# A change to a kernel

A Trainium2 kernel in raw Bass. Each change is traced through the code before it is run; then its result is given, and at the end why.

## The inputs

From the reference program:

~~~python
kernel_name = 'mk_adaln_attn_ffn_d1_seqx_r4_2db937'
~~~

The reference program's inputs, by name, type and shape:

~~~text
x: float32 [32, 64, 1024]
cond_128: float32 [32, 128]
fside_S_0: float32 [64]
L0_cond_W0: float32 [128, 128]
L0_cond_b0: float32 [128]
L0_cond_W1: float32 [128, 128]
L0_cond_b1: float32 [128]
L0_cond_W2: float32 [128, 8]
L0_cond_b2: float32 [8]
L0_cond_weight: float32 [8, 64, 64, 1]
L0_cond_bias_k: float32 [8, 64]
L0_attn_w_attn: float32 [3072, 1024]
L0_attn_w_proj: float32 [1024, 1024]
L0_attn_adapter_wte: float32 [10, 1024]
L0_attn_gating: float32 [1]
L0_cond2_weight: float32 [64, 16, 9]
L0_cond2_c_weight: float32 [64, 128]
L0_ffn_W_base: float32 [1024, 1024]
L0_ffn_b_base: float32 [1024]
L0_ffn_W_router: float32 [8, 1024]
L0_ffn_A: float32 [8, 16, 1024]
L0_ffn_B: float32 [8, 1024, 16]
~~~

## The kernel

This version passes the check below. Parts that the changes do not touch are left out, as marked.

~~~python
from contextlib import ExitStack
import numpy as np
import concourse.bass as bass
from concourse import mybir
F32 = mybir.dt.float32
F32R = mybir.dt.float32r
U32 = mybir.dt.uint32
ALU = mybir.AluOpType
ACT = mybir.ActivationFunctionType
AX = mybir.AxisListType.X
ds = bass.ds
P = 128
NB, NC, L = 32, 64, 1024
TOK = NB * NC
HD = 32
GH = P // HD
NG = L // P
UT = 512
NU = TOK // UT
UB = UT // NC
UP = UB // 2
KC = L // P
NP = NB // 2
NA = 10
NE, RANK = 8, 16
# ... lines 26 to 28 left out
KW = 2 * NC + 2 * NA
PH = 8
CONV = NC // CG
NF = L + NE * RANK + NE
HALF, KH = L // 2, KC // 2
NJ = NP // 2
NPROD = 7
A11, S1, A22, S2, A12, S4, S3, A21 = range(8)
WEIGHT_SLOT = (0, 3, 4, 5, 1, 2, 6)
B11, B21, B22, T1, T4, T2, T3 = range(NPROD)
NPREP, PREP = 16, HALF // 2
HIDDEN = NE * RANK + NE
# ... lines 41 to 44 left out
Q_, K_, V_ = 0, 1, 2
# ... lines 46 to 48 left out
def wait(eng, sem, value):
    if not isinstance(value, int) or value > 0:
        eng.wait_ge(sem, value)
def split_passes(hi_l, lo_l, hi_r, lo_r):
    return ((hi_l, hi_r), (hi_l, lo_r), (lo_l, hi_r))
class Space:
    def __init__(self, nc, prefix, at):
        self.nc, self.prefix, self.at = nc, prefix, at
# ... lines 57 to 63 left out
def mixing(nc, ctx, d, psum, z, z_f, z_raw, ctx_dram, aggb_dram, first_weights, places):
    wst, whi, wlo, whi_f, w_first, w_hi, w_lo = first_weights
    tiny_at, small_at, aggT_at, x_at, aggb_at = places
    bank = [psum[:, 512 * i:512 * (i + 1)] for i in range(8)]
    small_bank, turned_bank, agg_psum = bank[7], bank[3], bank[5:7]
    def sem(name):
        return ctx.enter_context(nc.semaphore(name))
    sb = Space(nc, "m", tiny_at).take
# ... lines 72 to 77 left out
    ident = sb("ident", [NB, NB])
# ... lines 79 to 83 left out
    sb = Space(nc, "m", small_at).take
# ... lines 85 to 92 left out
    NX = len(x_at)
# ... lines 94 to 117 left out
    x_in = [sem(f"m_x_in{j}") for j in range(NX)]
# ... lines 119 to 134 left out
        def load_x(sp, i):
            if i >= NX:
                sp.wait_ge(z_mm, i - NX + 1)
            sp.dma_start(xbuf[i % NX][:], d["x"][2 * i:2 * i + 2].rearrange("b c l -> (b c) l")).then_inc(x_in[i % NX], 16)
# ... lines 139 to 225 left out
    class Vector:
# ... lines 227 to 260 left out
        def weight_lo(dve, x):
            dve.wait_ge(w_hi[x], 1)
            dve.tensor_tensor(wlo[:, :, x, :], wst[:, :, x, :], whi_f[:, :, x, :], ALU.subtract).then_inc(w_lo[x], 1)
        def add(dve, i):
# ... lines 265 to 267 left out
            if i % 2 == 0:
                dve.tensor_tensor(raw_place(i), psum[:, 0:1024].rearrange("p (c t) -> p c t", t=P),
                                  bias.broadcast_to([P, KC, P]), ALU.add).then_inc(z_sum, 1)
            else:
                for half in range(2):
                    add = dve.tensor_tensor(raw_place(i)[:, 4 * half:4 * half + 4, :],
                                            slot_bank(i, half).rearrange("p (c t) -> p c t", t=P),
                                            bias.broadcast_to([P, 4, P]), ALU.add)
                add.then_inc(z_sum, 1)
        def low(dve, i):
            dve.wait_ge(z_hi, i + 1)
            dve.tensor_tensor(z_place(z, i, 1), raw_place(i), z_place(z_f, i, 0), ALU.subtract).then_inc(z_lo, 1)
# ... lines 280 to 286 stand in the diff
        def sem(name):
            return ctx.enter_context(nc.semaphore(name))
        Z = 2 * KC * UT * 4
        FORM = 2 * KH * HALF * 4
        def at(name, place, shape, dt=F32):
            return Space(nc, "f", place).take(name, shape, dt)
# ... lines 293 to 295 left out
        wform = [at(f"wform{i}", place, [P, 2, KH, HALF], F32R)
                 for i, place in enumerate([zbase + FORM * i for i in (0, 1, 2, 3, 6, 7)] + [wide_at])]
        PART = KH * P * 4
        act_hi = [at(f"act_hi{f}", acts_at + 2 * PART * f, [P, KH, P], F32R) for f in range(8)]
        act_lo = [at(f"act_lo{f}", acts_at + 2 * PART * f + PART, [P, KH, P], F32R) for f in range(8)]
        act_sum = [at(f"act_sum{f}", acts_at + 2 * PART * f + PART, [P, KH, P]) for f in range(8)]
        raw = at("raw", staged_at, [P, 2, KC, P])
        xt = [at("xt0", staged_at + 4 * PART, [P, L]), at("xt1", acts_at + 2 * PART * A21, [P, L])]
        s1 = at("s1", spare_at, [P, HALF])
# ... lines 305 to 308 left out
        prep_lo = at("prep_lo", staged_at, [P, NPROD, PREP], F32R)
        prep_hi = at("prep_hi", staged_at + NPROD * PREP * 4, [P, 5, PREP], F32R)
        adapters_at = zbase + NU * Z + 3 * KC * 3 * P * 4
# ... lines 312 to 314 left out
        prep_hi_two = adapters.take("prep_hi_two", [P, 2, PREP], F32R)
        both = Space(nc, "", adapters.at)
        ident = both.take("ident", [P, P])
# ... lines 318 to 322 left out
        sb = attn.take
# ... lines 324 to 351 left out
        pairs = Space(nc, "f", both.at)
        sb = pairs.take
        x1 = sb("x1", [P, 2, L])
        xn = sb("xn", [P, 2, L])
# ... lines 356 to 367 stand in the diff
        we = sb("we", [P, 2, 3, NE])
        hw = at("hw", staged_at + 4 * PART, [P, 2, P])
        hwThi = at("hwThi", staged_at + 4 * PART + 2 * P * 4, [P, 2, P], F32R)
        hwTlo = at("hwTlo", staged_at + 4 * PART + 4 * P * 4, [P, 2, P], F32R)
        assert attn.at <= nc.sbuf_usable_end and pairs.at <= nc.sbuf_usable_end
        bS, bY, bQ, bK, bV = bank[0:4], bank[4], bank[5], bank[6], bank[7]
        bAT, bPT, bAD = bS[0], bS[1:3], bS[3]
        SW = 2 * P
        score_slots = psum[:, 0:2 * UP * SW].rearrange("p (j c) -> p j c", c=SW)
        AKT, AVS = 2 * P, 3 * P
# ... lines 378 to 384 stand in the diff
        wte_lo = sem("a_wte_lo")
        mm_done = {Q_: sem("a_q_mm"), K_: sem("a_k_mm"), V_: sem("a_v_mm")}
# ... lines 387 to 391 left out
        v_tr = sem("a_v_tr")
# ... lines 393 to 409 left out
        aprobs = sem("a_aprobs")
# ... lines 411 to 422 left out
        y_copied = sem("a_y_copied")
# ... lines 424 to 426 left out
        edges = sem("f_edges")
        prep_in = sem("f_prep_in")
# ... lines 429 to 435 stand in the diff
        wh_lo = sem("f_wh_lo")
        lora_in = sem("f_lora_in")
# ... lines 438 to 442 left out
        x_in = [sem(f"f_x_in{t}") for t in range(2)]
# ... lines 444 to 446 left out
        prod = sem("f_prod")
        s1_set = sem("f_s1")
        v2_set = sem("f_v2")
        u22_set = sem("f_u22")
        u21_set = sem("f_u21")
        w12_set = sem("f_w12")
        row1_set = sem("f_row1")
# ... lines 454 to 464 stand in the diff
        hw_tr = sem("f_hw_tr")
        hwT_hi = sem("f_hwT_hi")
        hwT_set = sem("f_hwT_set")
        lora_mm = sem("f_lora_mm")
        stored = [sem(f"f_stored{t}") for t in range(2)]
# ... lines 470 to 487 left out
        def prep_at(n):
            g, u = n // NU, n % NU
            if n == NG * NU - 2:
                return NPREP - 1
            return 2 * g + u - 1 if n > 0 and u < 2 else None
        def prep_part(k):
            return k // 8, k % 8 // 2, k % 2
        def plain(f):
            t, half = {A11: (0, 0), A12: (0, 1), A21: (1, 0), A22: (1, 1)}[f]
            return raw[:, t, KH * half:KH * (half + 1), :]
        def ffn(G):
            return G >= NJ
# ... lines 500 to 509 left out
        def x_of(G, t):
            return xn[:, t, :] if ffn(G) else xt[t][:]
        @block.sync
        def _(sp):
            mix_sync.begin(sp)
            mix_sync.load_x(sp, 4)
            for dst, src in ((wte, "wteT"), (cosT, "cos"), (sinT, "sin"), (mask, "mask"), (ident, "ident"),
                             (gate, "gate"), (asel, "asel"), (amask, "amask"), (afold, "afold"), (alow, "alow")):
                sp.dma_start(dst[:], d[src]).then_inc(consts, 16)
# ... lines 519 to 521 left out
            sp.wait_ge(z_mm, NP)
            for dst, src in ((iota, "iota"), (bbase, "bbase"), (toep, "toep")):
                sp.dma_start(dst[:], d[src]).then_inc(fconsts, 16)
            def store_y(g, u):
                sp.wait_ge(y_copied, NU * g + u + 1)
                sp.dma_start(y_dram[u * UP:(u + 1) * UP, :, ds(g, 1), :].rearrange("i p a t -> p i (a t)"),
                             ysb[:].rearrange("p (i t) -> p i t", i=UP)).then_inc(y_out, 16)
            def load_prep(k, first_use):
                if first_use:
                    for x in (Q_, K_, V_):
                        sp.wait_ge(w_lo[x], k // 2 + 1 if k == 0 else (k + 1) // 2 + 1)
                gemm, c, h = prep_part(k)
                for r, (s0, s1, ds_) in enumerate(((B11, T1, 3), (B21, B22, 1))):
                    rows = (d["wprojT"][c + KH * r] if gemm == 0 else d["wffnT"][c + KH * r])[:, 0:L]
# ... lines 536 to 579 stand in the diff
            def unit_step(g, u):
                n = NU * g + u
                if n and prep_at(n - 1) is not None:
                    store_prep(prep_at(n - 1))
                if prep_at(n) is not None:
# ... lines 585 to 595 stand in the diff
                if t == 0:
                    sp.wait_ge(row1_set, 2 * G + 2)
                else:
                    sp.wait_ge(row2_set, G + 1)
# ... lines 600 to 608 stand in the diff
                wait(sp, conv_mm, 2 * (p - 1) if p >= 2 else 0)
                for f in range(PH):
                    q, u = (f - TAPS // 2) % PH, int(f < TAPS // 2)
                    sp.dma_start(x8[p % 2][CG * f:CG * (f + 1), :, u:u + L // PH],
                                 x1_dram[p].rearrange("(g c) (q m) -> c g q m", c=CG, q=PH)[:, :, q, :]
                                 ).then_inc(x8_in[p % 2], 16)
            def store_out(G, t):
                row_ready(G, t)
                p = 2 * (G - NJ) + t
# ... lines 618 to 626 stand in the diff
                    put_aside(G - 1, 0)
                    put_aside(G - 1, 1)
                load_y(G + 1)
                load_x(G + 1, 1)
# ... lines 631 to 640 stand in the diff
            def turn_group():
# ... lines 642 to 674 stand in the diff
            turn_group()
# ... lines 676 to 678 left out
            sp.wait_ge(y_out, 16 * NG * NU)
            for t in range(2):
                sp.wait_ge(stored[t], 16 * NJ)
        @block.gpsimd
        def _(pool):
# ... lines 684 to 687 left out
            pool.memset(aprob[:].bitcast(F32), 0.0).then_inc(cleared, 1)
# ... lines 689 to 706 stand in the diff
        def _(pe):
            mix_tensor.begin(pe)
            def attend_scores(m, groups):
# ... lines 710 to 716 left out
                for s in range(UP):
                    for b in range(2):
                        for t in range(2):
                            heads = slice(2 * HD * t, 2 * HD * (t + 1))
                            at = (s % 2) * SW
                            mm = pe.matmul(bS[2 * t + s // 2][NC * b:NC * b + NC, at:at + KW],
# ... lines 723 to 726 left out
            def attend_transposes(m):
                pe.wait_ge(aprobs, 2 * m + 2)
                for i in range(UP):
                    tr = pe.transpose(bAT[:, i * P:(i + 1) * P], aprob[:, i, :].bitcast(F32),
# ... lines 731 to 733 left out
                for t, dst in enumerate(bPT):
                    pe.wait_ge(probs, 2 * m + t + 1)
                    for j in range(4):
                        tr = pe.transpose(dst[:, j * P:(j + 1) * P],
                                          prob[t][:, 2 * j:2 * j + 2, :].rearrange("p h k -> p (h k)"), ident[:])
                    tr.then_inc(p_tr, 1)
            def attend_values(m, groups):
# ... lines 741 to 747 left out
                for s in range(UP):
                    for b in range(2):
                        for hp in range(2):
                            mm = pe.matmul(y[2 * HD * hp:2 * HD * (hp + 1), (2 * s + b) * NC:(2 * s + b + 1) * NC],
# ... lines 752 to 758 left out
            def project_chunk(x, dst, g, u, c):
# ... lines 760 to 763 left out
                for i, (w, zs) in enumerate(split_passes(whi, wlo, z[:, u, 0, c, :], z[:, u, 1, c, :])):
                    mm = pe.matmul(dst, w[:, c, x, :], zs,
# ... lines 766 to 776 left out
            def project_adapter(g, n):
# ... lines 778 to 780 left out
                for c in range(KC):
                    for i, w in enumerate((whi, wlo)):
                        mm = pe.matmul(bAD[:, 0:2 * P], wte2[:, c * 2 * NA:c * 2 * NA + P],
# ... lines 784 to 807 left out
            def product(G, i):
# ... lines 809 to 825 left out
                for c in range(KH):
                    for n, (a, w) in enumerate(split_passes(act_hi[i], act_lo[i], 0, 1)):
                        mm = pe.matmul(prod_bank[i][:], a[:, c, :], wform[i][:, w, c, :],
                                       start=(i < 4 and c == 0 and n == 0), stop=(c == KH - 1 and n == 2),
                                       skip_group_check=True)
                mm.then_inc(prod, 1)
            def convolve(p):
# ... lines 833 to 837 left out
                for b in range(2):
                    for g in range(CONV):
                        for j in range(2):
                            o = 512 * b + P * g
                            mm = pe.matmul(bConv[:, o:o + P], x8[p % 2][:, CONV * b + g, j:j + P], toep[:, g, j, :],
                                           start=(j == 0), stop=(j == 1))
                    mm.then_inc(conv_mm, 1)
            def hidden(G):
# ... lines 846 to 869 stand in the diff
                    mm = pe.matmul(dst[:], h[:, t, :], w[:, part, :], start=False, stop=True, skip_group_check=True)
                mm.then_inc(lora_mm, 1)
# ... lines 872 to 931 left out
        def _(act):
# ... lines 933 to 944 left out
            def split_hi(x, g, n):
# ... lines 946 to 949 left out
                act.activation(whi[:, :, x, :], wst[:, :, x, :], ACT.Copy).then_inc(w_hi[x], 1)
# ... lines 951 to 956 left out
            def attend_copies(m):
                act.wait_ge(a_tr, m + 1)
                wait(act, y_mm, m)
                act.activation(aT[:], bAT[:], ACT.Copy).then_inc(aT_copied, 1)
                for t, src in enumerate(bPT):
                    act.wait_ge(p_tr, 2 * m + t + 1)
                    act.activation(pT[t][:].rearrange("p s q -> p (s q)"), src[:], ACT.Copy).then_inc(pT_copied, 1)
            def y_copy(m):
                act.wait_ge(y_mm, m + 1)
                wait(act, y_out, 16 * m)
# ... lines 967 to 973 stand in the diff
                act.activation(prep_hi_two[:], prep_raw[:, 5:7, :], ACT.Copy).then_inc(prep_hi_set, 1)
            def high(G, f):
                if f == A21:
                    act.wait_ge(v2_set, NJ)
                    wait(act, hidden_mm, G - NJ)
                elif G:
                    act.wait_ge(prod, NPROD * (G - 1) + f + 1)
                if f in (S1, S2, S4, S3):
                    act.wait_ge(act_summed, 4 * G + 1 + (S1, S2, S4, S3).index(f))
                    src = act_sum[f][:]
                else:
                    if ffn(G):
                        act.wait_ge(conv_set, 4 * (G - NJ) + (2 if f in (A11, A12) else 4))
                    else:
                        act.wait_ge(y_in, 16 * (G + 1))
                    src = plain(f)
                act.activation(act_hi[f][:], src, ACT.Copy).then_inc(act_hi_set, 1)
            def first_share(G):
                act.wait_ge(prod, NPROD * G + 1)
                wait(act, v2_set, G)
                act.activation(s1[:], bA[:], ACT.Copy).then_inc(s1_set, 1)
# ... lines 995 to 1000 stand in the diff
                if att:
# ... lines 1002 to 1013 left out
                if u == 0:
                    act.wait_ge(akv_mm, g + 1)
                    wait(act, ak_tr, g)
                    act.activation(akv[:], bAD[0:2 * NA, 0:2 * P], ACT.Copy).then_inc(akv_copied, 1)
# ... lines 1018 to 1023 left out
                if u == 0:
                    act.wait_ge(ak_tr, g + 1)
                    wait(act, scores, 2 * n)
                    for h in range(GH):
                        at = 2 * NC + h % 2 * NA
# ... lines 1029 to 1064 left out
            next_forms(1)
            def group(G):
# ... lines 1067 to 1084 stand in the diff
                group(G)
        @block.vector
        def _(dve):
            mix_vector.begin(dve)
            mix_vector.add(dve, 0)
# ... lines 1090 to 1123 left out
            def attend_softmax(m):
# ... lines 1125 to 1153 left out
                dve.tensor_reduce(astat[:, 1, :], atmp[:], AX, ALU.add).then_inc(asum, 1)
# ... lines 1155 to 1163 left out
                flat = atmp[:].rearrange("p (t i h) a -> p t i (h a)", t=2, i=UP)
                dve.tensor_copy(parts[:, 0], flat).then_inc(aprob_hi, 1)
# ... lines 1166 to 1172 stand in the diff
                    wait(dve, prep_sum, done)
                    dve.tensor_tensor(part[:, dst, :], part[:, a, :], part[:, b, :], ALU.subtract).then_inc(prep_sum, 1)
                take(T3, B22, T1, 0)
# ... lines 1176 to 1181 stand in the diff
                    dve.wait_ge(prep_hi_set, 3 * k + n + 1)
                    dve.tensor_tensor(prep_lo[:, s0:s1_, :], prep_raw[:, s0:s1_, :], hi.bitcast(F32), ALU.subtract
                                      ).then_inc(prep_lo_set, 1)
            def add_up(G, f):
                if G:
                    dve.wait_ge(prod, NPROD * (G - 1) + f + 1)
# ... lines 1188 to 1191 left out
                if f == S1:
                    ins = dve.tensor_tensor(act_sum[S1][:], plain(A21), plain(A22), ALU.add)
                elif f == S2:
                    dve.wait_ge(act_summed, 4 * G + 1)
                    ins = dve.tensor_tensor(act_sum[S2][:], act_sum[S1][:], plain(A11), ALU.subtract)
                elif f == S4:
                    dve.wait_ge(act_summed, 4 * G + 2)
                    ins = dve.tensor_tensor(act_sum[S4][:], plain(A12), act_sum[S2][:], ALU.subtract)
                else:
                    ins = dve.tensor_tensor(act_sum[S3][:], plain(A11), plain(A21), ALU.subtract)
                ins.then_inc(act_summed, 1)
            def low(G, f):
                dve.wait_ge(act_hi_set, form_count(form_order, f, G))
                src = act_sum[f][:] if f in (S1, S2, S4, S3) else plain(f)
# ... lines 1206 to 1214 stand in the diff
                dve.wait_ge(v2_set, G + 1)
                dve.wait_ge(prod, NPROD * G + 2)
                dve.tensor_tensor(u2[:, 1, :], bC[:], u2[:, 1, :], ALU.add).then_inc(u22_set, 1)
            def share21(G):
                if ffn(G):
                    dve.wait_ge(lora_mm, 4 * (G - NJ) + 3)
                else:
                    dve.wait_ge(prod, NPROD * G + 3)
                dve.wait_ge(v2_set, G + 1)
                dve.tensor_tensor(u2[:, 0, :], bD[:], u2[:, 0, :], ALU.add).then_inc(u21_set, 1)
            def share12(G):
                dve.wait_ge(prod, NPROD * G + 4)
                dve.wait_ge(v2_set, G + 1)
# ... lines 1228 to 1241 stand in the diff
                                         other.rearrange("p (m q) -> p m q", q=PH), ALU.add)
            def out11(G):
                if ffn(G):
                    dve.wait_ge(lora_mm, 4 * (G - NJ) + 1)
                else:
                    dve.wait_ge(prod, NPROD * G + 5)
                out_half(G, 0, 0, bA, x_of(G, 0)[:, 0:HALF]).then_inc(row1_set, 1)
            def out12(G):
                if ffn(G):
                    dve.wait_ge(lora_mm, 4 * (G - NJ) + 2)
                else:
                    dve.wait_ge(prod, NPROD * G + 6)
                dve.wait_ge(w12_set, G + 1)
                out_half(G, 0, 1, bC, w12[:]).then_inc(row1_set, 1)
            def row2(G):
                dve.wait_ge(prod, NPROD * G + 7)
                dve.wait_ge(u21_set, G + 1)
                out_half(G, 1, 0, bB, u2[:, 0, :])
                out_half(G, 1, 1, bB, u2[:, 1, :]).then_inc(row2_set, 1)
            def convolved(p):
                t = p % 2
                dve.wait_ge(ctxb_in[t], 16 * (p // 2 + 1))
                for b in range(2):
                    dve.wait_ge(conv_mm, 2 * p + b + 1)
                    dve.tensor_tensor(
# ... lines 1267 to 1269 left out
                        .broadcast_to([P, CONV, PH, CG]), ALU.add).then_inc(conv_set, 1)
            def router(G):
                base = ROUTE_ALL * (G - NJ)
                count = [0]
                def done(ins):
                    ins.then_inc(route, 1)
                    count[0] += 1
# ... lines 1277 to 1292 stand in the diff
                then(dve.reciprocal(rs[:, :, 3:4], rs[:, :, 2:3]))
                then(dve.tensor_scalar(rs[:, :, 6:7], rs[:, :, 3:4], LORA_SCALE, None, ALU.mult))
                then(dve.tensor_tensor(rs[:, :, 7:8], rs[:, :, 1:2], rs[:, :, 6:7], ALU.mult))
                for t in range(2):
                    for k in range(2):
                        done(dve.tensor_scalar(we[:, t, k, :], iota[:], rs[:, t, 4 + k:5 + k], rs[:, t, 6 + k:7 + k],
                                               ALU.is_equal, ALU.mult))
                dve.wait_ge(route, base + count[0])
                then(dve.tensor_tensor(we[:, :, 2, :], we[:, :, 0, :], we[:, :, 1, :], ALU.add))
                assert count[0] == ROUTE_ALL
# ... lines 1303 to 1317 stand in the diff
                add_up(0, S4)
                add_up(0, S3)
                for f in (A11, S1, A22, A12):
                    low(0, f)
                dve.wait_ge(act_summed, 4)
                for f in (S2, S4):
                    low(0, f)
                low(0, S3)
            def unit_step(g, u):
                n = NU * g + u
                if n == 0:
# ... lines 1329 to 1331 left out
                    mix_vector.weight_lo(dve, V_)
                    mix_on(UP + 4, NP - 5)
                if n == 1:
# ... lines 1335 to 1340 stand in the diff
                rotate(Q_, bQ, qr, n, ((scores, 2 * n),), n)
                if n == 0:
                    mix_on(NP - 1, NP)
                if n == 1:
                    mix_vector.low(dve, NP - 1)
                    dve.memset(x8[0][0:P // 2, :, 0:1], 0.0).then_inc(edges, 1)
                    dve.memset(x8[0][P // 2:P, :, L // PH:L // PH + 1], 0.0).then_inc(edges, 1)
# ... lines 1348 to 1351 left out
                if u == 0:
# ... lines 1353 to 1356 left out
                    dve.tensor_scalar(avh[:], avs[:], alow[:, 0:1], None, ALU.mult).then_inc(avh_set, 1)
                    dve.wait_ge(avh_set, g + 1)
# ... lines 1359 to 1365 stand in the diff
                unit_step(n // NU, n % NU)
            attend_softmax(NG * NU - 1)
            def group(G):
# ... lines 1369 to 1417 left out
                if G == 1:
                    dve.wait_ge(y_copied, NG * NU)
                    dve.memset(x8[1][0:P // 2, :, 0:1], 0.0).then_inc(edges, 1)
                    dve.memset(x8[1][P // 2:P, :, L // PH:L // PH + 1], 0.0).then_inc(edges, 1)
                if G == 2:
                    dve.wait_ge(lora_in, 16)
# ... lines 1424 to 1442 stand in the diff
        zbase = -(-nc.sbuf_base // 32) * 32
        z = ctx.enter_context(nc.sbuf_tensor("z", [P, NU, 2, KC, UT], F32R))
        wst = ctx.enter_context(nc.sbuf_tensor("w_st", [P, KC, 3, P], F32))
        whi = ctx.enter_context(nc.sbuf_tensor("w_hi", [P, KC, 3, P], F32R))
        wlo = ctx.enter_context(nc.sbuf_tensor("w_lo", [P, KC, 3, P], F32R))
        w_in = ctx.enter_context(nc.semaphore("w_in"))
        w_first = {x: ctx.enter_context(nc.semaphore(f"w_first{x}")) for x in (Q_, K_, V_)}
# ... lines 1450 to 1456 stand in the diff
    cos = np.cos(angle).astype(np.float32).T
    sin = np.sin(angle).astype(np.float32).T
    q, k = np.arange(P)[:, None] % NC, np.arange(NC)[None, :]
    row, part = np.arange(P) % (GH * NA), np.arange(P) // (GH * NA)
    return {
        "asel": ((row[None, :] % NA == np.arange(2 * NA)[:, None] % NA) & (part < 3)[None, :]).astype(np.float32),
# ... lines 1463 to 1514 left out
~~~

## The check

Each version is built for the chip and then run in the instruction-level simulator with its race detector on. The run must end, and the outputs must be finite and agree with the reference within bounds. A version can fail by a data race, a semaphore race, a deadlock, NaN or inf, wrong values, a read of memory that it has not written, or a refusal by the build. The simulator fills memory that was never written with NaN and refuses most reads of bytes that still belong to an earlier tile.

## Change 1, to the kernel above

~~~diff
--- before.py
+++ after.py
@@ -280,7 +280,7 @@
     def clear(pool):
         pool.memset(aggT[:], 0.0).then_inc(cleared, 1)
     return (Sync, clear, Tensor, Scalar, Vector), ctx_out, z_mm, z_sum, z_lo
-def program(nc, d, psum, z, zbase, y_dram, x1_dram, xn_dram, w_forms, ctx_dram, aggb_dram, weights, out):
+def program(nc, d, psum, z, zbase, y_dram, x1_dram, w_forms, ctx_dram, aggb_dram, weights, out):
     wst, whi, wlo, whi_f, w_first, w_in, w_hi, w_lo = weights
     bank = [psum[:, 512 * i:512 * (i + 1)] for i in range(8)]
     with ExitStack() as ctx:
@@ -356,12 +356,11 @@
         loraB = sb("loraB", [P, 3, HALF])
         loraBlo = at("loraBlo", loraB.manual_sbuf_range[0], [P, 3, HALF], F32R)
         loraBhi = sb("loraBhi", [P, 3, HALF], F32R)
-        wh = sb("wh", [P, KC, HIDDEN])
-        whlo = at("whlo", wh.manual_sbuf_range[0], [P, KC, HIDDEN], F32R)
-        whhi = sb("whhi", [P, KC, HIDDEN], F32R)
+        wh = sb("wh", [P, KC, 2, HIDDEN])
+        wh_both = at("wh_both", wh.manual_sbuf_range[0], [P, KC, 2, HIDDEN], F32R)
         x8 = [x8, sb("x8_next", [P, 2 * CONV, L // PH + 1])]
         ctxb = [sb(f"ctxb{t}", [P, P]) for t in range(2)]
-        lg = sb("lg", [P, 2, NE])
+        hid = at("hid", adapters_at, [P, 2, HIDDEN])
         top = sb("top", [P, 2, 8])
         topi = sb("topi", [P, 2, 8], U32)
         rs = sb("rs", [P, 2, 8])
@@ -378,7 +377,9 @@
         AR = GH * NA
         bA, bC, bD, bB = bank[6], bank[5], bank[4], bank[7]
         prod_bank = (bA, bC, bD, bB, bA, bC, bB)
-        bConv, bH, bT = psum[:, 0:2 * 512], bank[2], bank[3]
+        bConv = psum[:, 0:2 * 512]
+        bHT = psum[:, 2 * 512:4 * 512].rearrange("p (t n) -> p t n", t=2)
+        HT = 512 - P
         consts = sem("a_consts")
         cleared = sem("a_cleared")
         wte_hi = sem("a_wte_hi")
@@ -429,7 +430,8 @@
         prep_sum = sem("f_prep_sum")
         prep_hi_set = sem("f_prep_hi")
         prep_lo_set = sem("f_prep_lo")
-        prep_out = sem("f_prep_out")
+        prep_lo_out = sem("f_prep_lo_out")
+        prep_hi_out = sem("f_prep_hi_out")
         wform_in = [sem(f"f_wform_in{i}") for i in range(NPROD)]
         wh_in = sem("f_wh_in")
         wh_hi = sem("f_wh_hi")
@@ -454,11 +456,12 @@
         row2_set = sem("f_row2")
         xn_set = sem("f_xn_set")
         x1_out = [sem(f"f_x1_out{t}") for t in range(2)]
-        xn_out = [sem(f"f_xn_out{t}") for t in range(2)]
         x8_in = [sem(f"f_x8_in{t}") for t in range(2)]
         conv_mm = sem("f_conv_mm")
         conv_set = sem("f_conv_set")
         hidden_mm = sem("f_hidden_mm")
+        hid_lo = sem("f_hid_lo")
+        hid_set = sem("f_hid_set")
         route = sem("f_route")
         route_exp = sem("f_route_exp")
         hw_set = sem("f_hw_set")
@@ -536,44 +539,46 @@
                     sp.dma_start(prep_raw[:, s0:s1 + 1:ds_, :],
                                  rows.rearrange("p (s n) -> p s n", s=2)[:, :, PREP * h:PREP * (h + 1)]).then_inc(prep_in, 16)
             def store_prep(k):
+                gemm, c, h = prep_part(k)
                 sp.wait_ge(prep_lo_set, 3 * (k + 1))
-                gemm, c, h = prep_part(k)
-                for part, s0, s1, src in ((0, 0, 5, prep_hi), (0, 5, 7, prep_hi_two), (1, 0, 7, prep_lo)):
+                for done, part, s0, s1, src in ((prep_lo_out, 1, 0, 7, prep_lo), (prep_hi_out, 0, 0, 5, prep_hi),
+                                                (prep_hi_out, 0, 5, 7, prep_hi_two)):
                     sp.dma_start(w_forms[gemm, s0:s1, :, part, c, PREP * h:PREP * (h + 1)].rearrange("s p n -> p s n"),
-                                 src[:].bitcast(F32)).then_inc(prep_out, 16)
-                sp.wait_ge(prep_out, 48 * (k + 1))
-            def load_form(gemm, i):
-                if gemm:
-                    sp.wait_ge(prod, NPROD * (NJ - 1) + i + 1)
-                sp.dma_start(wform[i][:].bitcast(F32), w_forms[gemm, WEIGHT_SLOT[i]]).then_inc(wform_in[i], 16)
+                                 src[:].bitcast(F32)).then_inc(done, 16)
+                sp.wait_ge(prep_lo_out, 16 * (k + 1))
+            def load_form(i):
+                sp.dma_start(wform[i][:].bitcast(F32), w_forms[0, WEIGHT_SLOT[i]]).then_inc(wform_in[i], 16)
             def load_y(G):
                 wait(sp, act_summed, 4 * G)
                 sp.wait_ge(y_out, 16 * (NU * (NG - 1) + G // 2 + 1))
                 sp.dma_start(raw[:], y_dram[2 * G:2 * G + 2].rearrange("i p k t -> p i k t")).then_inc(y_in, 16)
             def load_x(G, t):
+                p = 2 * (G % NJ) + t
                 if ffn(G):
-                    sp.wait_ge(xn_out[t], 16 * NJ)
+                    sp.wait_ge(x1_out[t], 16 * NJ)
+                    wait(sp, stored[t], 16 * (G - NJ))
+                    sp.dma_start(x1[:, t, :], x1_dram[p]).then_inc(x_in[t], 16)
+                    return
                 if t == 0:
                     wait(sp, row1_set, 2 * G - 1 if G else 0)
                 else:
                     wait(sp, v2_set, G)
-                p = 2 * (G % NJ) + t
-                rows = xn_dram[p] if ffn(G) else d["x"][2 * p:2 * p + 2].rearrange("b c l -> (b c) l")
-                sp.dma_start(x_of(G, t), rows).then_inc(x_in[t], 16)
+                sp.dma_start(xt[t][:], d["x"][2 * p:2 * p + 2].rearrange("b c l -> (b c) l")).then_inc(x_in[t], 16)
             def load_ctx(p):
                 wait(sp, conv_set, 2 * (p - 1) if p >= 2 else 0)
                 sp.dma_start(ctxb[p % 2][:], ctx_dram[:, p * P:(p + 1) * P].broadcast_to([P, P])).then_inc(ctxb_in[p % 2], 16)
             def early(u):
                 if u == 1:
                     sp.wait_ge(mm_done[V_], NU * (NG - 1) + 1)
-                    load_form(0, 0)
-                    load_form(0, 1)
+                    load_form(0)
+                    load_form(1)
                 if u == 2:
                     sp.wait_ge(mm_done[V_], NU * (NG - 1) + 2)
-                    load_form(0, 2)
-                    load_form(0, 3)
+                    load_form(2)
+                    load_form(3)
                 if u == NU - 1:
                     sp.wait_ge(mm_done[V_], NU * NG - 1)
+                    sp.wait_ge(prep_hi_out, 32 * NPREP)
                     load_y(0)
                     load_x(0, 0)
                     load_x(0, 1)
@@ -585,11 +590,16 @@
                     load_prep(prep_at(n), u == 0 or n == 1)
                 if last(g):
                     early(u)
+                if n == NG * NU - 1:
+                    sp.wait_ge(mm_done[V_], NU * NG)
+                    for i in range(4, NPROD):
+                        load_form(i)
                 if not first(g, u):
                     store_y(*((g, u - 1) if u else (g - 1, NU - 1)))
                 if u == 2 and not last(g):
                     for x in (Q_, K_, V_):
                         sp.wait_ge(w_lo[x], g + 1)
+                    sp.wait_ge(prep_hi_out, 32 * (prep_at(n - 1) + 1))
                     sp.dma_start(wst[:], d["wqkvT"][ds(g + 1, 1)].rearrange("a p k x c -> p (a k) x c")
                                  ).then_inc(w_in, 16)
             def row_ready(G, t):
@@ -600,9 +610,6 @@
             def put_aside(G, t):
                 row_ready(G, t)
                 sp.dma_start(x1_dram[2 * G + t], x1[:, t, :]).then_inc(x1_out[t], 16)
-            def keep(G, t):
-                sp.wait_ge(xn_set, 2 * G + t + 1)
-                sp.dma_start(xn_dram[2 * G + t], xn[:, t, :]).then_inc(xn_out[t], 16)
             def spread(p):
                 load_ctx(p)
                 sp.wait_ge(x1_out[p % 2], 16 * (p // 2 + 1))
@@ -618,9 +625,6 @@
                 sp.dma_start(out[2 * p:2 * p + 2].rearrange("b c l -> (b c) l"), x1[:, t, :]).then_inc(stored[t], 16)
             for n in range(NG * NU):
                 unit_step(n // NU, n % NU)
-            sp.wait_ge(mm_done[V_], NU * NG)
-            for i in range(4, NPROD):
-                load_form(0, i)
             store_y(NG - 1, NU - 1)
             def proj_group(G):
                 if G >= 1:
@@ -631,10 +635,7 @@
                 if G == 0:
                     sp.wait_ge(y_out, 16 * NG * NU)
                     sp.dma_start(loraB[:, 0:2, :], d["loraB"].rearrange("p (s n) -> p s n", s=2)).then_inc(lora_in, 16)
-                    sp.dma_start(wh[:], d["wffnT"][:, :, L:NF].rearrange("q p n -> p q n")).then_inc(wh_in, 16)
-                if G >= 1:
-                    keep(G - 1, 0)
-                    keep(G - 1, 1)
+                    sp.dma_start(wh[:, :, 1, :], d["wffnT"][:, :, L:NF].rearrange("q p n -> p q n")).then_inc(wh_in, 16)
                 if G in (1, 2):
                     spread(G - 1)
                 load_x(G + 1, 0)
@@ -642,33 +643,20 @@
                 G = NJ - 1
                 put_aside(G - 1, 0)
                 put_aside(G - 1, 1)
-                load_form(1, 0)
-                keep(G - 1, 0)
-                load_form(1, 1)
-                keep(G - 1, 1)
-                load_form(1, 2)
-                load_form(1, 3)
                 spread(2)
-                load_form(1, 4)
                 spread(3)
-                load_form(1, 5)
                 put_aside(G, 0)
-                load_form(1, 6)
+                load_x(G + 1, 0)
                 put_aside(G, 1)
-                keep(G, 0)
-                load_x(G + 1, 0)
-                keep(G, 1)
                 load_x(G + 1, 1)
             def ffn_group(G):
                 if G > NJ:
+                    load_x(G, 0)
                     store_out(G - 1, 1)
-                if G < 2 * NJ - 1:
-                    load_x(G + 1, 1)
+                    load_x(G, 1)
                 if G < 2 * NJ - 2:
                     spread(2 * (G - NJ + 2))
                     spread(2 * (G - NJ + 2) + 1)
-                if G < 2 * NJ - 1:
-                    load_x(G + 1, 0)
                 store_out(G, 0)
             for G in range(NJ - 1):
                 proj_group(G)
@@ -689,18 +677,16 @@
             pool.wait_ge(z_mm, NP)
             pool.memset(vbd[:], 0.0).then_inc(cleared, 1)
             def add_bias(G, t):
-                if t == 0:
-                    pool.wait_ge(row1_set, 2 * G + 2)
-                else:
-                    pool.wait_ge(row2_set, G + 1)
-                wait(pool, xn_out[t], 16 * G)
+                pool.wait_ge(x_in[t], 16 * (G + 1))
+                if G > NJ and t == 0:
+                    pool.wait_ge(row1_set, 2 * G - 1)
+                if G > NJ and t == 1:
+                    pool.wait_ge(v2_set, G)
                 pool.tensor_tensor(xn[:, t, :].rearrange("p (m q) -> p q m", q=PH),
                                    x1[:, t, :].rearrange("p (q m) -> p q m", q=PH),
                                    bbase[:].rearrange("p (m q) -> p q m", q=PH), ALU.add).then_inc(xn_set, 1)
             pool.wait_ge(fconsts, 16 * NFCONST)
-            pool.wait_ge(v_tr, NG * NU)
-            pool.wait_ge(aprobs, 2 * NG * NU)
-            for G in range(NJ):
+            for G in range(NJ, 2 * NJ):
                 for t in range(2):
                     add_bias(G, t)
         @block.tensor
@@ -846,24 +832,24 @@
                 j = G - NJ
                 if j == 0:
                     pe.wait_ge(wh_lo, 1)
-                wait(pe, hw_set, j)
+                    pe.wait_ge(y_copied, NG * NU)
+                wait(pe, hid_set, j)
+                wait(pe, hwT_set, j)
                 for t, halves in enumerate(((A11, A12), (A21, A22))):
                     for half, f in enumerate(halves):
                         pe.wait_ge(act_set, form_count(low_order, f, G))
                         for c in range(KH):
-                            for n, (a, w) in enumerate(split_passes(act_hi[f], act_lo[f], whhi, whlo)):
-                                mm = pe.matmul(bH[:, HIDDEN * t:HIDDEN * (t + 1)], a[:, c, :], w[:, KH * half + c, :],
-                                               start=(half == 0 and c == 0 and n == 0),
-                                               stop=(half == 1 and c == KH - 1 and n == 2))
+                            w = wh_both[:, KH * half + c, :, :]
+                            pe.matmul(bHT[:, t, 0:2 * HIDDEN], act_hi[f][:, c, :], w.rearrange("p s n -> p (s n)"),
+                                      start=(half == 0 and c == 0), stop=False, skip_group_check=True)
+                            mm = pe.matmul(bHT[:, t, 0:HIDDEN], act_lo[f][:, c, :], w[:, 0, :],
+                                           start=False, stop=(half == 1 and c == KH - 1), skip_group_check=True)
                 mm.then_inc(hidden_mm, 1)
             def turn_hidden(G):
                 j = G - NJ
-                if j == 0:
-                    pe.wait_ge(y_copied, NG * NU)
                 pe.wait_ge(hw_set, j + 1)
-                wait(pe, hwT_set, j)
                 for t in range(2):
-                    tr = pe.transpose(bT[:, P * t:P * (t + 1)], hw[:, t, :], ident[:])
+                    tr = pe.transpose(bHT[:, t, HT:512], hw[:, t, :], ident[:])
                 tr.then_inc(hw_tr, 1)
             def low_rank(G, dst, t, part):
                 for h, w in split_passes(hwThi, hwTlo, loraBhi, loraBlo):
@@ -967,7 +953,7 @@
                 act.activation(ysb[:], y_bank(m)[:], ACT.Copy).then_inc(y_copied, 1)
             def prep_high(k):
                 act.wait_ge(prep_in, 32 * (k + 1))
-                wait(act, prep_out, 48 * k)
+                wait(act, prep_hi_out, 32 * k)
                 act.activation(prep_hi[:, 0:3, :], prep_raw[:, 0:3, :], ACT.Copy).then_inc(prep_hi_set, 1)
                 act.wait_ge(prep_sum, 4 * (k + 1))
                 act.activation(prep_hi[:, 3:5, :], prep_raw[:, 3:5, :], ACT.Copy).then_inc(prep_hi_set, 1)
@@ -995,6 +981,15 @@
             def next_forms(G):
                 for f in form_order(G)[:-1]:
                     high(G, f)
+                    if G == NJ and f == A12:
+                        load_form(4)
+                    if G == NJ and f == A21:
+                        load_form(5)
+                    if G == NJ and f == S4:
+                        load_form(6)
+            def load_form(i):
+                act.wait_ge(prod, NPROD * (NJ - 1) + i + 1)
+                act.dma_start(wform[i][:].bitcast(F32), w_forms[1, WEIGHT_SLOT[i]]).then_inc(wform_in[i], 16)
             def unit_step(g, u):
                 n = NU * g + u
                 att = not first(g, u)
@@ -1067,18 +1062,24 @@
                 j = G - NJ
                 high(G, S3)
                 if ffn(G):
+                    act.wait_ge(hidden_mm, j + 1)
+                    wait(act, hw_set, j)
+                    act.activation(hid[:], bHT[:, :, HIDDEN:2 * HIDDEN], ACT.Copy).then_inc(hid_lo, 1)
                     act.wait_ge(route, ROUTE_EXP + ROUTE_ALL * j)
                     act.activation(rs[:, :, 1:2], rs[:, :, 0:1], ACT.Exp).then_inc(route_exp, 1)
                 first_share(G)
                 if ffn(G):
                     act.wait_ge(hw_tr, j + 1)
                     wait(act, lora_mm, 4 * j)
-                    act.activation(hwThi[:].rearrange("p t k -> p (t k)"), bT[:, 0:2 * P], ACT.Copy).then_inc(hwT_hi, 1)
+                    act.activation(hwThi[:], bHT[:, :, HT:512], ACT.Copy).then_inc(hwT_hi, 1)
+                if G == NJ - 1:
+                    for i in range(4):
+                        load_form(i)
                 if G < 2 * NJ - 1:
                     next_forms(G + 1)
                 if G == 2:
                     act.wait_ge(wh_in, 16)
-                    act.activation(whhi[:], wh[:], ACT.Copy).then_inc(wh_hi, 1)
+                    act.activation(wh_both[:, :, 0, :], wh[:, :, 1, :], ACT.Copy).then_inc(wh_hi, 1)
                     act.wait_ge(lora_diff, 1)
                     act.activation(loraBhi[:], loraB[:], ACT.Copy).then_inc(lora_hi, 1)
             for G in range(1, 2 * NJ):
@@ -1166,7 +1167,7 @@
                 dve.wait_ge(aprob_hi, m + 1)
                 dve.tensor_tensor(parts[:, 1], flat, parts[:, 0].bitcast(F32), ALU.subtract).then_inc(aprobs, 1)
                 dve.tensor_copy(parts[:, 2], parts[:, 0].bitcast(F32)).then_inc(aprobs, 1)
-            def prep(k):
+            def prep_sums(k):
                 dve.wait_ge(prep_in, 32 * (k + 1))
                 part = prep_raw
                 def take(dst, a, b, done):
@@ -1176,6 +1177,7 @@
                 take(T1, T1, B11, 0)
                 take(T2, B22, T1, 4 * k + 2)
                 take(T4, B21, T2, 4 * k + 3)
+            def prep_low(k):
                 for n, (s0, s1_, hi) in enumerate(((0, 3, prep_hi[:, 0:3, :]), (3, 5, prep_hi[:, 3:5, :]),
                                                    (5, 7, prep_hi_two[:]))):
                     dve.wait_ge(prep_sum, 4 * (k + 1))
@@ -1206,9 +1208,15 @@
                 dve.tensor_tensor(act_lo[f][:], src, act_hi[f][:].bitcast(F32), ALU.subtract).then_inc(act_set, 1)
             def shares(G):
                 dve.wait_ge(s1_set, G + 1)
-                dve.wait_ge(x_in[0], 16 * (G + 1))
+                if ffn(G):
+                    dve.wait_ge(xn_set, 2 * (G - NJ) + 1)
+                else:
+                    dve.wait_ge(x_in[0], 16 * (G + 1))
                 dve.tensor_tensor(w12[:], s1[:], x_of(G, 0)[:, HALF:L], ALU.add)
-                dve.wait_ge(x_in[1], 16 * (G + 1))
+                if ffn(G):
+                    dve.wait_ge(xn_set, 2 * (G - NJ) + 2)
+                else:
+                    dve.wait_ge(x_in[1], 16 * (G + 1))
                 dve.tensor_tensor(u2[:], x_of(G, 1).rearrange("p (s n) -> p s n", s=2),
                                   s1[:].rearrange("p (s n) -> p s n", s=1).broadcast_to([P, 2, HALF]), ALU.add
                                   ).then_inc(v2_set, 1)
@@ -1228,14 +1236,9 @@
                 dve.tensor_tensor(w12[:], bB[:], w12[:], ALU.add).then_inc(w12_set, 1)
             def out_half(G, t, half, src, other):
                 if ffn(G):
-                    if G == NJ:
-                        dve.wait_ge(x1_out[t], 16 * NJ)
-                        dve.wait_ge(xn_set, 2 * (NJ - 1) + t + 1)
-                    wait(dve, stored[t], 16 * (G - NJ))
+                    dve.wait_ge(xn_set, 2 * (G - NJ) + t + 1)
                     return dve.tensor_tensor(x1[:, t, HALF * half:HALF * (half + 1)], src[:], other, ALU.add)
-                if G:
-                    dve.wait_ge(x1_out[t], 16 * G)
-                    dve.wait_ge(xn_set, 2 * (G - 1) + t + 1)
+                wait(dve, x1_out[t], 16 * G)
                 span = slice(P // 2 * half, P // 2 * (half + 1))
                 return dve.tensor_tensor(x1[:, t, :].rearrange("p (q m) -> p m q", q=PH)[:, span, :],
                                          src.rearrange("p (m q) -> p m q", q=PH),
@@ -1277,16 +1280,15 @@
                 def then(ins):
                     done(ins)
                     dve.wait_ge(route, base + count[0])
-                both_h = bH[:, 0:2 * HIDDEN].rearrange("p (t n) -> p t n", t=2)
-                logits = both_h[:, :, NE * RANK:HIDDEN]
-                dve.wait_ge(hidden_mm, G - NJ + 1)
-                done(dve.tensor_copy(lg[:], logits))
-                done(dve.max(top[:, 0, :], bH[:, NE * RANK:HIDDEN]))
-                then(dve.max(top[:, 1, :], bH[:, HIDDEN + NE * RANK:2 * HIDDEN]))
+                dve.wait_ge(hid_lo, G - NJ + 1)
+                dve.tensor_tensor(hid[:], bHT[:, :, 0:HIDDEN], hid[:], ALU.add).then_inc(hid_set, 1)
+                dve.wait_ge(hid_set, G - NJ + 1)
+                done(dve.max(top[:, 0, :], hid[:, 0, NE * RANK:HIDDEN]))
+                then(dve.max(top[:, 1, :], hid[:, 1, NE * RANK:HIDDEN]))
                 done(dve.tensor_tensor(rs[:, :, 0:1], top[:, :, 1:2], top[:, :, 0:1], ALU.subtract))
                 assert count[0] == ROUTE_EXP
-                done(dve.max_index(topi[:, 0, :], top[:, 0, :], lg[:, 0, :]))
-                then(dve.max_index(topi[:, 1, :], top[:, 1, :], lg[:, 1, :]))
+                done(dve.max_index(topi[:, 0, :], top[:, 0, :], hid[:, 0, NE * RANK:HIDDEN]))
+                then(dve.max_index(topi[:, 1, :], top[:, 1, :], hid[:, 1, NE * RANK:HIDDEN]))
                 then(dve.tensor_copy(rs[:, :, 4:6], topi[:, :, 0:2]))
                 dve.wait_ge(route_exp, G - NJ + 1)
                 then(dve.tensor_scalar(rs[:, :, 2:3], rs[:, :, 1:2], 1.0, None, ALU.add))
@@ -1303,15 +1305,14 @@
                 wait(dve, hw_tr, G - NJ)
                 for t in range(2):
                     ins = dve.tensor_tensor(hw[:, t, :].rearrange("p (e r) -> p e r", r=RANK),
-                                            bH[:, HIDDEN * t:HIDDEN * t + P].rearrange("p (e r) -> p e r", r=RANK),
+                                            hid[:, t, 0:P].rearrange("p (e r) -> p e r", r=RANK),
                                             we[:, t, 2, :].rearrange("p (e a) -> p e a", a=1).broadcast_to([P, NE, RANK]),
                                             ALU.mult)
                 ins.then_inc(hw_set, 1)
             def split_hidden(G):
                 dve.wait_ge(hwT_hi, G - NJ + 1)
                 wait(dve, lora_mm, 4 * (G - NJ))
-                dve.tensor_tensor(hwTlo[:].rearrange("p t k -> p (t k)"), bT[:, 0:2 * P],
-                                  hwThi[:].rearrange("p t k -> p (t k)").bitcast(F32), ALU.subtract).then_inc(hwT_set, 1)
+                dve.tensor_tensor(hwTlo[:], bHT[:, :, HT:512], hwThi[:].bitcast(F32), ALU.subtract).then_inc(hwT_set, 1)
             def first_forms():
                 add_up(0, S1)
                 add_up(0, S2)
@@ -1335,6 +1336,8 @@
                     dve.wait_ge(cleared, NCLEAR - 1)
                 if not first(g, u):
                     attend_softmax(n - 1)
+                if prep_at(n) is not None:
+                    prep_sums(prep_at(n))
                 rotate(K_, bK, kr, n, ((kbd_set, n),), n)
                 if n == 0:
                     mix_on(NP - 5, NP - 1)
@@ -1359,7 +1362,7 @@
                     wait(dve, y_mm, n)
                     dve.tensor_tensor(avbd[:], avs[:], avh[:].bitcast(F32), ALU.subtract).then_inc(avbd_set, 1)
                 if prep_at(n) is not None:
-                    prep(prep_at(n))
+                    prep_low(prep_at(n))
                 if n == NG * NU - 1:
                     first_forms()
             for n in range(NG * NU):
@@ -1424,19 +1427,18 @@
                     dve.tensor_tensor(loraB[:, 2, :], loraB[:, 0, :], loraB[:, 1, :], ALU.subtract).then_inc(lora_diff, 1)
                 if G == 3:
                     dve.wait_ge(wh_hi, 1)
-                    dve.tensor_tensor(whlo[:], wh[:], whhi[:].bitcast(F32), ALU.subtract).then_inc(wh_lo, 1)
+                    dve.tensor_tensor(wh_both[:, :, 1, :], wh[:, :, 1, :], wh[:, :, 0, :], ALU.subtract).then_inc(wh_lo, 1)
                     dve.wait_ge(lora_diff, 1)
                     dve.wait_ge(lora_hi, 1)
                     dve.tensor_tensor(loraBlo[:], loraB[:], loraBhi[:].bitcast(F32), ALU.subtract).then_inc(lora_lo, 1)
             for G in range(2 * NJ):
                 group(G)
-ROUTE_EXP, ROUTE_ALL = 4, 16
+ROUTE_EXP, ROUTE_ALL = 3, 15
 def build(nc, d, out):
     y_dram = nc.dram_tensor("y_scratch", (NP, P, NG, P), F32).ap()
     ctx_dram = nc.dram_tensor("ctx_scratch", (1, TOK), F32).ap()
     aggb_dram = nc.dram_tensor("aggb_scratch", (1, TOK), F32).ap()
     x1_dram = nc.dram_tensor("x1_scratch", (NP, P, L), F32).ap()
-    xn_dram = nc.dram_tensor("xn_scratch", (NP, P, L), F32).ap()
     w_forms = nc.dram_tensor("w_forms", (2, NPROD, P, 2, KH, HALF), F32).ap()
     with ExitStack() as ctx:
         psum = ctx.enter_context(nc.psum_tensor("psum", [P, 8 * 512], F32))
@@ -1450,7 +1452,7 @@
         w_his = {x: ctx.enter_context(nc.semaphore(f"w_hi_set{x}")) for x in (Q_, K_, V_)}
         w_los = {x: ctx.enter_context(nc.semaphore(f"w_lo_set{x}")) for x in (Q_, K_, V_)}
         weights = (wst, whi, wlo, whi[:, :, :, :].bitcast(F32), w_first, w_in, w_his, w_los)
-        program(nc, d, psum, z, zbase, y_dram, x1_dram, xn_dram, w_forms, ctx_dram, aggb_dram, weights, out)
+        program(nc, d, psum, z, zbase, y_dram, x1_dram, w_forms, ctx_dram, aggb_dram, weights, out)
 def constants():
     theta = (1.0 / 10000.0 ** (np.arange(0, HD, 2, dtype=np.float32) / HD)).astype(np.float32)
     angle = np.outer(np.arange(NC, dtype=np.float32), theta).astype(np.float32)
~~~

### Trace

1. The hunks, in order:
- `program` and `build` lose `xn_dram`; `keep` and `xn_out` go.
- `wh` becomes `[P, KC, 2, HIDDEN]` with the alias `wh_both`; `lg` goes; `hid` is placed at `adapters_at`.
- `bH`, `bT` become `bHT` (banks 2 and 3), with transposes at columns 384:512.
- `prep_out` splits into `prep_lo_out` and `prep_hi_out`; new `hid_lo`, `hid_set`.
- SP: `store_prep`, `load_form`, ffn `load_x`, `early`, an extra wait before `wst`, forms 4 to 6 earlier, `turn_group` and `ffn_group` reordered.
- Pool: `add_bias` moves to the ffn groups.
- PE: `hidden` uses 272 columns; some waits move.
- ACT: second-GEMM form loads, the `hid` copy, `wh_both`.
- DVE: `prep` splits in two; `shares`, `out_half` and `router` change; ROUTE constants become 3 and 15.

2. Sizes. NP=16, NJ=8, NU=4, NG=8, so units n run 0..31, projection groups 0..7 and ffn groups 8..15. Old `wh` plus `whhi` took 2·4352 = 8704 bytes; the new `wh` takes 8·2·136·4 = 8704. `lg` frees 64 bytes. `hid` takes 1088 bytes over dead adapter space. No growth.

3. Prep stores. Per part k, `prep_lo_out` gains 16 and `prep_hi_out` gains 32. `store_prep(k)` ends with `sp.wait_ge(prep_lo_out, 16 * (k + 1))`, so `load_prep(k+1)` and, through `prep_in`, `prep_low(k+1)` follow the low store. ACT waits `prep_hi_out` at 32k before rewriting `prep_hi`. Can increments of k and k+1 mix? `store_prep(k+1)` needs `prep_lo_set` at 3(k+2), after `prep_high(k+1)` saw 32(k+1). No mix.

4. Does `wst` or `raw` overwrite a store still reading? At u=2, n=4g+2, `prep_at(n-1)` is 2g and `prep_hi_out` at 32(2g+1) is awaited, the value just issued. At n=31, part 15 is stored first, then `early(3)` waits 512 before `load_y(0)`. `early(1)` at n=29 reads `w_forms[0]` (parts 0..7), and SP had already waited at n=26 for 32·13. Closed.

5. `prep_sums` now stands before `rotate(K_...)`. Can it block on SP? SP's `load_prep` with first use waits `w_lo[x]`: for u=0, k=2g-1, the value is g+1. If DVE wrote some `wlo` of group g later in that same unit, a cycle would form. The DVE body before `rotate(K_` holds no split for g≥1, except in calls. K and Q of unit 4g need their new weights to be projected, so a split later in that unit could concern V only. Lines 1348 to 1351 and the body of `rotate` are left out, so this stays unproved. For n=1, value 1 is met by unit 0's work. SP's earlier `store_y(n-2)` depends on unit n-1 attention, whose softmax DVE has issued already.

6. Forms 4 to 6 at n=31 wait `mm_done[V_]` at 32 before `store_y(7, 2)`. Does V of unit 31 need that store? Store 30 is needed by `y_copy(31)` through `wait(act, y_out, 16 * m)` = 496; V of 31 is projected in unit 31, before that copy. `load_y(0)` precedes the wait, so `first_forms` can run. No cycle shows.

7. Second-GEMM loads on ACT. `load_form(i)` waits `prod` at 49+i+1, the last reader of `wform[i]`. `w_forms[1]` was complete before `load_y(0)`, and ACT waits `y_in`, so the DRAM read is ordered. `wform_in[i]` still reaches 16, then 32. Does ACT block products 0..3 of group 7? Their forms were written by `next_forms(7)`, and `first_share` precedes. `high(8, A12)` already needs 54, the same as `load_form(4)`. Product 5 needs `u22_set` (product 1, v2) and product 6 needs `w12_set` (product 3, v2), both DVE work on group 7 that uses no later ACT result. `form_order` is left out; the value 56 at form 6 is also what `high(8, S3)` asks. No cycle found.

8. The x1 path. `load_x(8, t)` waits `x1_out[t]` at 128, all eight asides, so `x1[:, t]` is free and `x1_dram` is written. The x_in count after projection is 128; ffn group 8 makes it 144 = 16·9, the value `add_bias` awaits. The dropped `v_tr` and `aprobs` waits are covered, since this load follows `row1_set` of group 7. For G>8, `row1_set` at 2G-1 is `out11(G-1)`, the last reader of `xn[0]`; `v2_set` at G is `shares(G-1)`, the reader of `xn[1]`. DVE is strict FIFO, as the Trainium skill's PSUM page says, and `share21` also waits `v2_set`.

9. Ffn SP order. G=9 loads t=0 after `stored[0]` at 16, stores (8,1), then loads t=1 after `stored[1]` at 16. Could `shares(9)` precede `row2(8)` and so block? Both use the single `u2`, and `row2(8)` must read it before `shares(9)` rewrites it. `out_half` waits `xn_set` at 2j+t+1, so Pool has read x1 before DVE overwrites it. The middle trip, G=12, gives the same differences; G=15 has no further load.

10. Hidden matmuls. The first one starts columns 0:272 of bank 2+t; the low one adds to 0:136 with high weights. The other half is high×low, so `hid` adds up all three passes. The Trainium skill's PSUM page says `first_mm` clears the whole bank's bits: the transposes at 384:512 do that only after `hw_set`, when the sums have been read. Columns 136:272 never see `stop=True`; the same page gives `last_mm` no effect, and `skip_group_check` is set. The simulator's own view is not shown.

11. Bank conflicts in 2 and 3. ACT reads after `hidden_mm`, DVE after `hid_lo`, PE transposes after `hw_set`, ACT reads after `hw_tr`, DVE after `hwT_hi`; the next `hidden` waits `hwT_set`. It is one chain. For j=0, `y_copied` at 32 covers the attention uses. `hid` is rewritten only after `wait(act, hw_set, j)`.

12. Does ACT's new `hidden_mm` wait hang? Old ACT already waited `route`, itself after `hidden_mm`, at that spot. PE's `hwT_set` wait needs `turn_hidden` of the previous group, and `next_forms` on ACT follows `hw_tr`, so forms force that order anyway.

13. Weights and router. DMA fills `wh[:, :, 1]`, ACT writes slot 0, DVE subtracts in place after `wh_hi`, PE waits `wh_lo`. The route count loses one copy before the exp: two maxima plus one subtraction is 3, total 15. `max_index` reads SBUF `hid` after `hid_set`.

14. No fault is proved. The riskiest new access is the x1 reload over a live tile, closed by `wait(sp, stored[t], 16 * (G - NJ))` with `x1_out` at 128. The residue is the unseen split lines of step 5, which could only give a hang. The forecast is a pass.

Verdict before the run: it passes the check (chance of passing: 80 in 100).

### Result

The version read memory that it had not written, or went out of bounds.

~~~text
RuntimeError: Attempt to read data for sbuf tensor f_wh_131 (id: 92) accessed memory that's potentially conflicting with
  - f_wh_both_132 (line 58, 
~~~

## Trying a fix

The message, cut after `line 58,`, names a read through `f_wh_131` of bytes conflicting with `f_wh_both_132`; line 58 falls in a left-out part of `Space`. Change 1 places `wh_both` over `wh`. SP fills slot 1 through `wh`; at G == 2 ACT writes slot 0 through `wh_both`; at G == 3 DVE, after `wh_hi`, reads `wh[:, :, 0, :]`, whose bytes now belong to the other tensor. That operand sets the fault off; timing is not involved. The old code read the high part through `whhi`'s own bitcast. A repair can give every access one owner. One F32R tensor with a bitcast view, like `whi_f`, does so. The other printed alias, `loraBlo`, is written after the last read of `loraB`.

~~~diff
--- before.py
+++ after.py
@@ -357,6 +357,6 @@
         loraBlo = at("loraBlo", loraB.manual_sbuf_range[0], [P, 3, HALF], F32R)
         loraBhi = sb("loraBhi", [P, 3, HALF], F32R)
-        wh = sb("wh", [P, KC, 2, HIDDEN])
-        wh_both = at("wh_both", wh.manual_sbuf_range[0], [P, KC, 2, HIDDEN], F32R)
+        wh_both = sb("wh_both", [P, KC, 2, HIDDEN], F32R)
+        wh = wh_both[:, :, :, :].bitcast(F32)
         x8 = [x8, sb("x8_next", [P, 2 * CONV, L // PH + 1])]
         ctxb = [sb(f"ctxb{t}", [P, P]) for t in range(2)]
~~~

The DMA, the ACT copy, the DVE subtraction and the matmuls now name one tensor, so no read meets another owner's bytes. The size stays 8704 bytes and all waits stay; DMA into a bitcast F32R tile already occurs for `wform`. The new risk is a build rule on that view. More weight falls on what the stop hid: the ffn groups, above all columns 136:272 of `bHT`, read without `stop=True`, and the reloaded `x1`. A pass is still more likely. Chance of passing: 71 in 100.

The patched version was refused by the build.

~~~text
DOES NOT COMPILE: [INTERNAL_ERROR] [NCC_INLA001] Unhandled exception with message: === BIR verification failed ===
Reason: Instruction output is consumed by FP32r matmult I-6724 but is not rounded to FP32r
Instruction: I-493
Opcode: DMACopy
Instruction Source: (DMACopy: I-493)Source Kernel "kernel:"File "kernel.py",line 638
Output index: 0
Argument AP:
Access Pattern: [[2176,128],[272,8],[1,136]]
Offset: 136
Memory Location: {f_wh_both_131}@SB<0,213760>(128x8704)#Internal DebugInfo: <f_wh_both_131||[128, 8, 2, 136]>
[cut]
~~~

### A second try, on top of the first

The run shows that the first patch fell short. The build refused it before any simulation, so the ownership diagnosis was not tested. With `wh` a view of `wh_both`, SP's load into slot 1 became a writer of the F32R tensor: I-493 has offset 136, which is `HIDDEN`, and pattern `[[2176,128],[272,8],[1,136]]`, exactly `wh[:, :, 1, :]`. Matmult I-6724 consumes that tensor and requires rounded producers, and this `DMACopy` does not round. The trace is cut after the location. The raw weights therefore need an F32 tensor, while ACT and DVE alone write `wh_both`. `xn` is idle until `add_bias(NJ, 0)`, so its bytes can hold the raw 4352; the high part is read through `wh_both` bitcast.

~~~diff
--- before.py
+++ after.py
@@ -358,5 +358,5 @@
         loraBhi = sb("loraBhi", [P, 3, HALF], F32R)
         wh_both = sb("wh_both", [P, KC, 2, HIDDEN], F32R)
-        wh = wh_both[:, :, :, :].bitcast(F32)
+        wh = at("wh", xn.manual_sbuf_range[0], [P, KC, HIDDEN])
         x8 = [x8, sb("x8_next", [P, 2 * CONV, L // PH + 1])]
         ctxb = [sb(f"ctxb{t}", [P, P]) for t in range(2)]
@@ -636,5 +636,5 @@
                     sp.wait_ge(y_out, 16 * NG * NU)
                     sp.dma_start(loraB[:, 0:2, :], d["loraB"].rearrange("p (s n) -> p s n", s=2)).then_inc(lora_in, 16)
-                    sp.dma_start(wh[:, :, 1, :], d["wffnT"][:, :, L:NF].rearrange("q p n -> p q n")).then_inc(wh_in, 16)
+                    sp.dma_start(wh[:], d["wffnT"][:, :, L:NF].rearrange("q p n -> p q n")).then_inc(wh_in, 16)
                 if G in (1, 2):
                     spread(G - 1)
@@ -1080,5 +1080,5 @@
                 if G == 2:
                     act.wait_ge(wh_in, 16)
-                    act.activation(wh_both[:, :, 0, :], wh[:, :, 1, :], ACT.Copy).then_inc(wh_hi, 1)
+                    act.activation(wh_both[:, :, 0, :], wh[:], ACT.Copy).then_inc(wh_hi, 1)
                     act.wait_ge(lora_diff, 1)
                     act.activation(loraBhi[:], loraB[:], ACT.Copy).then_inc(lora_hi, 1)
@@ -1428,5 +1428,5 @@
                 if G == 3:
                     dve.wait_ge(wh_hi, 1)
-                    dve.tensor_tensor(wh_both[:, :, 1, :], wh[:, :, 1, :], wh[:, :, 0, :], ALU.subtract).then_inc(wh_lo, 1)
+                    dve.tensor_tensor(wh_both[:, :, 1, :], wh[:], wh_both[:, :, 0, :].bitcast(F32), ALU.subtract).then_inc(wh_lo, 1)
                     dve.wait_ge(lora_diff, 1)
                     dve.wait_ge(lora_hi, 1)
~~~

Both writers of `wh_both` now write F32R, and no raw read touches its bytes. Raw `wh` fits in the 8192 bytes of `xn`; its DMA follows the last `y_out`, DVE reads it at G == 3, and Pool writes `xn` only after the `x1` reload at group 8. The total stays 8704 new bytes. The new risk is an attention tile under `xn` not ordered by `y_out`; the untested ffn half, with columns 136:272 unstopped, remains the larger doubt. Chance of passing: 70 in 100.

The patched version passed the check.

The run confirms that raw weights in F32 under `xn`, and a bitcast read of the high part, satisfy both rules (no chip run). It removes the read that the checker refused, with every wait kept, and uses only idle bytes of `xn`. The weights that it computes are the same as in the failing version, so it answers the checks and mends nothing that a chip would meet; that no attention tile there conflicts rested on left-out lines. Try 1's "The other printed alias" is false: `act_sum` and `act_lo` share an address too. The move was not tested apart from the bitcast read.

## Why change 1 failed

The deciding rule is the checker's: in most reads, this one included, bytes must be read through the tensor that last wrote them, even where the address and bits are the same. The first message names a read through `wh` that conflicts with `wh_both`. It is cut before it names an instruction, so that the read is DVE's slot 0 operand is inferred from the code. Before the change the high part was a tensor of its own, and the alias `whlo` was only written at that point.

The second rule comes from the build's refusal: in most cases a write that the build counts as feeding a FP32r matmult must be rounded to FP32r, a load of raw input among them. It counted SP's load into slot 1, although DVE overwrites those bytes before PE reads them. The failing version kept it, since SP loaded the raw weights into an F32 tensor. The first try broke it by giving that load the F32R tensor as its destination. A DMA is not refused as such: `load_form` fills the F32R `wform` through a bitcast view and builds. Its source `w_forms` was stored from the F32R tiles `prep_hi`, `prep_hi_two` and `prep_lo`, while `wffnT` is raw input; that this is the difference is inferred.

By the code, `wh_hi` already orders ACT's write before DVE's read, so in the failing version a chip would fetch the right bytes; only the checker objects (chip not run).

The trace in hindsight. Step 13 went wrong. It says "DMA fills `wh[:, :, 1]`, ACT writes slot 0, DVE subtracts in place after `wh_hi`" and checks only the semaphore order. It dropped the handle names and took them to be interchangeable because the bytes are shared. The printed diff had all three lines: the alias declaration, ACT's write and DVE's read. The removed line beside it, which read `whhi[:].bitcast(F32)`, showed the value read back through the tensor that had been written.

Step 2 counted the 8704 bytes correctly but did not follow the two handles over them. Step 14 then ranked the x1 reload as the riskiest access and left only a possible hang. The recounted figures hold: 54 and 56 for `prod`, 512 for `prep_hi_out`, 3 and 15 for the route counts. The possible hang of step 5 was not borne out: the patched version leaves the waits of that step unchanged and passes. The doubt of step 10 about columns 136:272 was not borne out either.

To carry over. When a change merges two tensors into one buffer with an alias, list for each slice the handle that last wrote it, and check that every later read uses that handle, with a bitcast if needed. A semaphore that orders the bytes does not satisfy this checker's ownership rule. Before merging the handles into one F32R tensor, check also that no raw load then becomes a producer for its matmuls.
